# A change to a kernel

A Trainium2 kernel in raw Bass. Each change is traced through the code before it is run; then its result is given, and at the end why.

## The inputs

From the reference program:

~~~python
kernel_name = 'mk_seq_postln_d1_jaxref_r8_d1e1ea'
~~~

The reference program's inputs, by name, type and shape:

~~~text
L0_attn_x: float32 [2, 1024, 256]
L0_attn_wq_w: float32 [256, 256]
L0_attn_wq_b: float32 [256]
L0_attn_wk_w: float32 [64, 256]
L0_attn_wk_b: float32 [64]
L0_attn_wv_w: float32 [64, 256]
L0_attn_wv_b: float32 [64]
L0_attn_cp_w: float32 [256, 256]
L0_attn_cp_b: float32 [256]
L0_ffn_gate_w: float32 [16, 256]
L0_ffn_gate_b: float32 [16]
L0_ffn_w1_shared: float32 [256, 176]
L0_ffn_w2_shared: float32 [176, 256]
L0_ffn_w3_shared: float32 [256, 176]
L0_ffn_w1_routed: float32 [16, 256, 176]
L0_ffn_w2_routed: float32 [16, 176, 256]
L0_ffn_w3_routed: float32 [16, 256, 176]
~~~

## The kernel

This version passes the check below. Parts that the changes do not touch are left out, as marked.

~~~python
from contextlib import ExitStack
import concourse.bass as bass
import numpy as np
from concourse import mybir
F32 = mybir.dt.float32
F32R = mybir.dt.float32r
BF16 = mybir.dt.bfloat16
U16 = mybir.dt.uint16
U32 = mybir.dt.uint32
ALU = mybir.AluOpType
ACT = mybir.ActivationFunctionType
AX_X = mybir.AxisListType.X
P = 128
B, T, C = 2, 1024, 256
NH, G = 16, 4
NKV = NH // G
HD = C // NH
KVW = NKV * HD
KC = C // P
TT = T // P
HALF = 512
NHALF = T // HALF
TH = HALF // P
NE, HID, TOPK = 16, 176, 4
# ... lines 25 to 34 left out
ROWS = len(PAIRS) * HD
MROWS = 2
QROWS = ROWS + MROWS
NSLOT = 3
# ... lines 39 to 45 stand in the diff
REG = B * T + P
META = 3 * TOPK
ROW = C + META
NTILE = 2 * -(-(B * T * TOPK // P + NE) // 2)
# ... lines 50 to 55 left out
NXS, NYS, NSEL, AHEAD = 3, 2, 6, 3
NSCAT = 8
HEADGROUPS = [(b, q, g) for b in range(B) for q in range(NHALF) for g in range(NKV)]
NK = len(HEADGROUPS)
def max_units(q):
    if q:
        return [(i, (h,), c, HALF, c0) for i in range(TH, TT) for h in range(G) for c0, c in ((0, HALF), (HALF, (i + 1) * P - HALF))]
    units = [(0, (0, 1, 2, 3), P, P, 0)] + [(1, (h, h + 1), 2 * P, 2 * P, 0) for h in (0, 2)]
    units += [(i, (h,), (i + 1) * P, HALF, 0) for i in (2, 3) for h in range(G)]
    return units
# ... lines 66 to 75 stand in the diff
def rows_items(b, q):
    items = []
    for s in range(TH + 3):
        for lag, name in ((0, "yT"), (1, "cp"), (2, "ln"), (3, "x1T")):
            if 0 <= s - lag < TH:
# ... lines 81 to 88 stand in the diff
LAND = 2.3
LAND_W = 6.0
def span(kind, item):
    if kind == "xT":
# ... lines 93 to 96 left out
        return 1.8, 0, 0.6
    if kind == "smax":
        q = HEADGROUPS[item[1]][1]
        i, heads, n, _, c0 = max_units(q)[item[2]]
# ... lines 101 to 114 stand in the diff
def weight_units():
    after = {("wA", 0, 3): [("evac", 0)]}
    units = [("wA", 3 * c, min(3 * c + 3, NX)) for c in range(6)]
    units += [("wB", 3 * c, min(3 * c + 3, NX)) for c in range(6)]
    units += [("wU", e) for e in range(10)]
    projected = [("split", B - 1, m, half) for m in range(KC + 1) for half in range(NHALF)] + [("v", B - 1), ("wT", 3)]
    after[("wB", 0, 3)] = projected
    after[("wU", 1)] = [("kload", B - 1, half) for half in range(NHALF)]
    after[("wU", 2)] = [("pv", NK // B - 1, len(exp_steps(1)) - 1)]
    after[("wU", 5)] = [("qload", s) for s in range(NK // 2)]
# ... lines 125 to 134 stand in the diff
        need = []
        if kind == "proj":
            _, b, m, half = item
            need = [("xT", b, KC - 1, half), ("wT", 1)]
            if b:
                need += [("kload", b - 1, half), ("qload", 2 * half), ("qload", 2 * half + 1)]
        elif kind == "v":
            need = [("xT", item[1], KC - 1, NHALF - 1), ("wT", 2)]
        elif kind == "xT" and item[1]:
            need = [("v", item[1] - 1), ("proj", item[1] - 1, KC, 1)]
        elif kind == "split":
            need = [("proj",) + item[1:]]
        elif kind == "kload":
            need = [("split", item[1], 0, item[2])]
            if item[1:] == (0, 0):
                need.append(("split", 0, 1, 0))
        elif kind == "qload":
            s = item[1]
            b, q, g = HEADGROUPS[2 * s]
            need = [("split", b, 1 + g // 2, q)]
            if s >= NSLOT:
                last = 2 * (s - NSLOT) + 1
                need.append(("st", last, len(exp_steps(HEADGROUPS[last][1])) - 1, G - 1))
# ... lines 158 to 163 stand in the diff
                need.append(("mrow", item[1] - 1))
        elif kind == "st":
            _, k, n, h = item
            need = [("mrow", k)]
# ... lines 168 to 170 left out
        elif kind == "pv":
            _, k, n = item
            need = [("st", k, n, G - 1), ("v", HEADGROUPS[k][0])]
            if n == 0 and k:
                need.append(("evac", k - 1))
        elif kind == "evac":
            need = [("pv", item[1], len(exp_steps(HEADGROUPS[item[1]][1])) - 1)]
            if item[1] >= 2:
                need.append(("norm", item[1] - 2))
        elif kind == "norm":
            need = [("evac", item[1])]
# ... lines 182 to 184 left out
        elif kind == "yT":
            _, b, i = item
            need = [("norm", (b * NHALF + i // TH) * NKV + NKV - 1)]
        elif kind == "cp":
            need = [("yT",) + item[1:], ("wT", 3)]
        elif kind == "ln":
            need = [("cp",) + item[1:]]
        elif kind == "x1T":
            need = [("ln",) + item[1:]]
        elif kind == "gate":
            need = [("x1T", item[1], item[2] * TH + TH - 1)]
        elif kind == "route":
            need = [("gate",) + item[1:]]
        elif kind == "rank":
            need = [("route",) + item[1:]]
        elif kind == "list":
            need = [("rank", B - 1, NHALF - 2)]
# ... lines 202 to 204 left out
        if kind in S_KINDS and len(rings["S"]) >= 4:
            at_ = max(at_, rings["S"][-4])
        if kind in T_KINDS and len(rings["T"]) >= 3:
            at_ = max(at_, rings["T"][-3])
        return at_
    def start(item):
        t = ready(item)
# ... lines 212 to 221 stand in the diff
            return max(t, clock["sp"])
        return max(t, clock["pe"])
    def put(item):
        kind = item[0]
        t = start(item)
        pe, act, dve = span(kind, item)
        end = t
# ... lines 229 to 234 left out
        if kind in T_KINDS:
            rings["T"].append(end + HOP)
        if kind in S_KINDS:
            rings["S"].append(end + HOP)
        end += HOP
        if kind in ("split", "cp") or kind == "st" and item[3] == G - 1 and exp_steps(HEADGROUPS[item[1]][1])[item[2]][2]:
            while scatters and max(clock["pool"], scatters[0][0]) + 1.05 <= end + 0.2:
                scatter()
# ... lines 243 to 249 stand in the diff
            clock["sp"] = end = t if item == ("qload", 0) else t + 0.65 * len(PAIRS)
            end += LAND
        elif kind == "mrow":
            clock["sp"] = max(clock["sp"], end) + 0.65
            end = clock["sp"] + LAND - 0.65
        elif kind in ("ln", "gate"):
# ... lines 256 to 261 left out
        at_, item = scatters.pop(0)
        seq.append(item)
        clock["pool"] = max(clock["pool"], at_) + 1.05
    def behind(last):
        busy = clock["pe"]
        if background and (last or clock["sp"] <= busy and len(parts) < 3
# ... lines 268 to 272 left out
            clock["sp"] = max(clock["sp"], clock["pe"]) + (2.6 if u[0] == "wB" else 1.3)
            seq.append(("wload",) + u)
            parts.append((clock["sp"] + LAND_W, u))
        if lows and (last or lows[0][0] <= busy and clock["dve"] <= busy + 0.3):
            u = lows.pop(0)[1]
# ... lines 278 to 285 stand in the diff
                lows.append((clock["act"] + HOP, u))
            else:
                clock["pool"] = max(clock["pool"], clock["act"]) + 1.7
            seq.append(("wsplit",) + u)
        if scatters and (last or max(scatters[0][0], clock["pool"]) <= busy + 1.0):
            scatter()
    exps = [("st", k, n, h) for k, n in STEPS for h in range(G)]
    pvs = [("pv", k, n) for k, n in STEPS]
    loads = []
    for s in range(NK // 2):
        b, q, g = HEADGROUPS[2 * s]
        if g == 0:
            loads.append(("kload", b, q))
# ... lines 299 to 316 stand in the diff
        found = []
        for rank, stream in enumerate(streams):
            if at[rank] == len(stream):
                continue
            item = stream[at[rank]]
            t = start(item)
# ... lines 323 to 329 stand in the diff
                wait = max(wait, 0.3)
            found.append((wait if wait > 0.05 else 0.0, rank))
        return sorted(found)
    def take(rank):
        item = streams[rank][at[rank]]
        at[rank] += 1
        put(item)
        for e, busy in enumerate(span(item[0], item)):
# ... lines 338 to 346 left out
        for item in seq[state[2]:]:
# ... lines 348 to 393 left out
S_NO, T_NO = count(*S_KINDS), count(*T_KINDS)
BEFORE_LATE = {"S": sum(i[0] in S_KINDS for i in SEQ), "T": sum(i[0] in T_KINDS for i in SEQ)}
PV_NO, EVAC_NO = count("pv"), count("evac")
PROJ_NO, CP_NO, LN_NO = count("proj"), count("cp"), count("ln")
SEL_NO = {item: n + 1 for n, item in enumerate(
    i for i in SEQ if i[0] == "st" and i[3] == G - 1 and exp_steps(HEADGROUPS[i[1]][1])[i[2]][2])}
# ... lines 400 to 406 stand in the diff
AORDER = [u for u in WORDER if u[0] != "wB"]
BORDER = [u for u in WORDER if u[0] == "wB"]
def attention_moe(nc, x, wq_w, wq_b, wk_w, wk_b, wv_w, wv_b, cp_w, cp_b, gate_w, gate_b,
                  w1_shared, w2_shared, w3_shared, w1_routed, w2_routed, w3_routed,
                  rot_q, rot_k, expert_of, iota_e, out):
# ... lines 412 to 414 left out
    with ctx:
        def sem(name):
            return ctx.enter_context(nc.semaphore(name))
# ... lines 418 to 420 left out
        def sb(name, shape, dt=F32):
            width = 2 if dt is BF16 else 4
            size = -(-int(np.prod(shape[1:])) * width // 32) * 32
            t = nc.alloc_sbuf_tensor_at(name, shape, dt, offset=place[0])
            place[0] += size
            assert place[0] <= TOP, name
            return t
        ident = sb("ident", [P, P])
        ident_b = sb("ident_b", [P, P], BF16)
        mask_b = sb("mask_b", [P, P], BF16)
        tri_b = sb("tri_b", [P, P], BF16)
        ones_b = sb("ones_b", [P, P], BF16)
        eps_pow = sb("eps_pow", [P, TH])
# ... lines 434 to 437 left out
        gb_b = sb("gb_b", [P, NE])
        iota_b = sb("iota_b", [P, NE])
        regb = sb("regb", [P, NE])
        m128 = sb("m128", [P, NE])
        one16 = sb("one16", [P, NE])
        base = sb("base", [P, NE])
# ... lines 444 to 464 left out
        MX = sb("MX", [P, 2, G, TH])
        M2 = sb("M2", [P, MROWS, G * TH], BF16)
        MT = sb("MT", [MROWS * G * TH, P], BF16)
        st1 = sb("st1", [P, 6])
# ... lines 469 to 474 stand in the diff
        st2 = sb("st2", [P, 2, 6])
        mv2 = sb("mv2", [P, NSHP, 2, 2])
        ve2 = sb("ve2", [P, NSHP, 2])
# ... lines 478 to 494 left out
        weights = place[0]
        wB = sb("wB", [P, NX, C], F32R)
# ... lines 497 to 509 left out
        wq_n = sb("wq_n", [P, KC, C])
        wk_n = sb("wk_n", [KVW, C])
# ... lines 512 to 514 left out
        rq = sb("rq", [P, KC, P])
        rk = sb("rk", [KVW, KVW])
        bq_n = sb("bq_n", [P, KC])
        bk_n = sb("bk_n", [KVW, 1])
# ... lines 519 to 524 left out
        xT = sb("xT", [P, KC, T])
        rest = sb("rest", [P, NREST, HALF])
        kp = sb("kp", [KVW, 3, T], BF16)
        KS = [sb("KS0", [QROWS, NKV, T], BF16)]
        V = [sb("V0", [P, TT, NKV, 2 * HD])]
# ... lines 530 to 538 left out
        yT = sb("yT", [P, 2, KC, P])
# ... lines 540 to 543 left out
        x1T = sb("x1T", [P, KC, HALF])
# ... lines 545 to 553 left out
        psY = pb("psY", [P, 2, HALF], F32, moe)
        moe.close()
        att = ExitStack()
        psS = pb("psS", [P, 4, HALF], F32, att)
# ... lines 558 to 569 stand in the diff
        s_T = sem("s_T")
        s_Tfree = sem("s_Tfree")
        s_part1 = sem("s_part1")
        s_part2 = sem("s_part2")
        s_part3 = sem("s_part3")
        s_kload = [[sem(f"s_kload{b}_{h}") for h in range(NHALF)] for b in range(B)]
        s_qload = [sem(f"s_qload{i}") for i in range(NSLOT)]
        s_m2 = sem("s_m2")
        s_mrow = sem("s_mrow")
        s_res = sem("s_res")
        s_diag = sem("s_diag")
        s_pv = sem("s_pv")
# ... lines 582 to 587 stand in the diff
        s_slot = sem("s_slot")
        s_scat = [sem(f"s_scat{i}") for i in range(GROUPS)]
        s_dve = sem("s_dve")
# ... lines 591 to 630 left out
        x1 = x1row[:, :, 0:C]
        ID, WT, DT = slice(C, C + TOPK), slice(C + TOPK, C + 2 * TOPK), slice(C + 2 * TOPK, ROW)
        def tile_of(b, i):
            return b * TT + i
# ... lines 635 to 648 left out
        @block.sync
        def _(sp):
            def xload(b, half):
                t0 = b * T + half * HALF
# ... lines 653 to 670 stand in the diff
            def queries_part(s, part):
                b, q, g = HEADGROUPS[2 * s]
                m = g // 2
                sp.wait_ge((s_part1, s_part2, s_part3)[part], PROJ_NO[("proj", b, 1 + m, q)])
# ... lines 675 to 678 left out
            def load_weights(u):
# ... lines 680 to 688 left out
                if u[0] == "wA":
                    parts = [(wA_raw[:, :, 1, :], slice(0, KA))]
                else:
                    parts = [(wB_raw[0:KB, :, :], slice(KA, HID)), (wB_raw[KB2:KB2 + KB, :, :], slice(KA, HID))]
# ... lines 693 to 715 left out
            def run(item):
# ... lines 717 to 723 left out
                elif kind == "qload":
                    s = item[1]
                    if s >= NSLOT:
                        last = 2 * (s - NSLOT) + 1
                        sp.wait_ge(s_T, T_NO[("st", last, len(exp_steps(HEADGROUPS[last][1])) - 1, G - 1)])
# ... lines 729 to 733 left out
                        xload(1, 1)
                    if s == 3:
                        sp.wait_ge(s_const, CONSTS)
                        sp.dma_start(xs_dram[NE * REG:NE * REG + NE * P, :].rearrange("(m p) c -> p m c", p=P),
# ... lines 738 to 744 stand in the diff
                elif kind == "wload":
                    freed(item[1:])
                    load_weights(item[1:])
            for item in SEQ:
# ... lines 749 to 752 left out
            sp.wait_ge(s_S, S_NO[LASTCP])
            for u in LASTU[4:]:
                load_weights(u)
            def pads(e0):
                if e0 == 0:
                    sp.wait_ge(s_bi, 1)
                _, rows = nc.values_load_multi_w_load_instructions(
# ... lines 760 to 763 left out
            sp.wait_ge(s_S, S_NO[LASTGATE])
            sp.wait_ge(s_Sfree, S_NO[("list", 0)])
# ... lines 766 to 768 left out
            for n in range(NRP):
# ... lines 770 to 773 left out
                if n % 2 == 0:
                    _, rows = nc.values_load_multi_w_load_instructions(
# ... lines 776 to 797 left out
        def _(pool):
            chain = [0]
            def link(ins):
                chain[0] += 1
                ins.then_inc(s_pool, 1)
                pool.wait_ge(s_pool, chain[0])
            for m in (ident, ident_b, mask_b, padrow):
                nc.gpsimd.memset(m[:, :], 0.0).then_inc(s_const, 1)
            for m in (tri_b, ones_b):
                nc.gpsimd.memset(m[:, :], 1.0).then_inc(s_const, 1)
            pool.wait_ge(s_const, 6)
            for m in (ident, ident_b):
                nc.gpsimd.affine_select(out=m[:, :], in_=m[:, :], compare_op=ALU.not_equal, fill=1.0, base=0,
                                        pattern=[[-1, P]], channel_multiplier=1).then_inc(s_const, 1)
            nc.gpsimd.affine_select(out=mask_b[:, :], in_=mask_b[:, :], compare_op=ALU.is_ge, fill=NEG, base=0,
                                    pattern=[[-1, P]], channel_multiplier=1).then_inc(s_const, 1)
            nc.gpsimd.affine_select(out=tri_b[:, :], in_=tri_b[:, :], compare_op=ALU.is_ge, fill=0.0, base=-1,
                                    pattern=[[1, P]], channel_multiplier=-1).then_inc(s_const, 1)
            nc.gpsimd.memset(eps_pow[:, :], -0.5).then_inc(s_const, 1)
            nc.gpsimd.memset(padrow[:, ID], -1.0).then_inc(s_const, 1)
            pool.dma_start(cp_n[:, :, :], cp_w.rearrange("(m p) c -> p m c", p=P)).then_inc(s_wload2, 16)
            pool.dma_start(cpb_b[:, :], cp_b.partition_broadcast(P)).then_inc(s_wload2, 16)
            pool.dma_start(gb_b[:, :], gate_b.partition_broadcast(P)).then_inc(s_wload2, 16)
            pool.dma_start(iota_b[:, :], iota_e.partition_broadcast(P)).then_inc(s_wload2, 16)
            nc.gpsimd.iota(x1row[:, :, DT], pattern=[[P * TOPK, NT], [1, TOPK]], base=-FAR, channel_multiplier=TOPK,
                           allow_small_or_imprecise_dtypes=True).then_inc(s_const, 1)
            nc.gpsimd.iota(jcol[:, :], pattern=[[0, 1]], base=0, channel_multiplier=1,
# ... lines 825 to 830 stand in the diff
                if n == 0:
                    pool.wait_ge(s_slot, h + 1)
                    pool.wait_ge(s_const, CONSTS)
# ... lines 834 to 837 left out
            def run(item):
                kind = item[0]
                if kind == "split":
                    _, b, m, half = item
                    n = PROJ_NO[("proj", b, m, half)] - 1
                    rows = KVW if m == 0 else P
                    part = (kp if m == 0 else qp[:, m - 1, :, :])[:, :, half * HALF:(half + 1) * HALF]
                    pool.wait_ge(s_part2, n + 1)
                    nc.gpsimd.tensor_tensor(part[:, 2, :], rest[0:rows, n % NREST, :], part[:, 1, :], ALU.subtract).then_inc(s_part3, 1)
                elif kind == "norm":
                    b, i = divmod(item[1], NHALF * NKV)
                    if item[1] == 0:
                        pool.wait_ge(s_wload2, 16 * WLOADS2)
                    if i == 0:
                        pool.wait_ge(s_T, T_NO[("xT", b, KC - 1, NHALF - 1)])
                    row = x1[:, tile_of(b, i), :]
                    nc.gpsimd.tensor_tensor(row, row, cpb_b[:, :], ALU.add).then_inc(s_res, 1)
                elif item in SEL_NO:
                    _, k, n, _ = item
                    pool.wait_ge(s_Tfree, T_NO[item])
                    blk = prob[:, (PV_NO[("pv", k, n)] - 1) % NPROB, :, 0:P]
                    nc.gpsimd.affine_select(out=blk, in_=blk, compare_op=ALU.is_ge, fill=0.0, base=0,
                                            pattern=[[0, G], [1, P]], channel_multiplier=-1).then_inc(s_diag, 1)
# ... lines 861 to 867 stand in the diff
                    nc.gpsimd.memset(wB_raw[:, :, :], 0.0).then_inc(s_wzero, 1)
                elif kind == "wsplit":
                    u = item[1:]
                    if u[0] == "wB":
# ... lines 872 to 874 left out
                    nc.gpsimd.tensor_tensor(lo, raw, hi.bitcast(F32), ALU.subtract).then_inc(s_wlo, 1)
# ... lines 876 to 883 left out
            def choose(n):
# ... lines 885 to 893 left out
                nc.gpsimd.tensor_scalar(dst[:, j, :], prs[:, j, :, 1, 0], float(FAR), None, ALU.add).then_inc(s_sel, 1)
# ... lines 895 to 905 left out
            for n in range(NRP):
# ... lines 907 to 909 left out
                if NSCAT + n < TH * TOPK:
                    scatter_rows(B - 1, NHALF - 1, NSCAT + n)
            for n in range(NSHP):
                pool.wait_ge(s_var2, n + 1)
# ... lines 914 to 922 stand in the diff
                kind = item[0]
                if kind in T_KINDS:
                    ps = psR2 if item in LATE else psT[:, (T_NO[item] - 1) % 3, :]
                if kind == "st":
# ... lines 927 to 931 left out
                    act.wait_ge(s_T, T_NO[item])
                    nc.scalar.activation(prob[:, step % NPROB, h, 0:HALF - c0], ps[:, 0:HALF - c0], ACT.Exp).then_inc(s_Tfree, 1)
                elif kind == "evac":
                    k = item[1]
                    if k >= 2:
                        act.wait_ge(s_S, S_NO[("norm", k - 2)])
                    act.wait_ge(s_pv, PV_NO[("pv", k, len(exp_steps(HEADGROUPS[k][1])) - 1)])
                    nc.scalar.copy(O[:, k % 2, :], psO[:, :]).then_inc(s_evac, 1)
                elif kind == "wT":
                    act.wait_ge(s_T, T_NO[item])
                    if item[1] == 0:
                        nc.scalar.copy(wqT[:, :, :], ps.rearrange("p (k o) -> p k o", k=KC)).then_inc(s_Tfree, 1)
# ... lines 944 to 961 left out
                elif kind == "proj":
                    _, b, m, half = item
                    rows = KVW if m == 0 else P
                    part = (kp if m == 0 else qp[:, m - 1, :, :])[:, :, half * HALF:(half + 1) * HALF]
                    bias = bk[:, 0:1] if m == 0 else bq[:, m - 1:m]
# ... lines 967 to 972 left out
                    act.wait_ge(s_S, S_NO[item])
                    nc.scalar.activation(part[:, 0, :], psS[0:rows, (S_NO[item] - 1) % 4, 0:HALF], ACT.Identity,
                                         bias=bias).then_inc(s_part1, 1)
                elif kind == "split":
                    _, b, m, half = item
                    n = PROJ_NO[("proj", b, m, half)] - 1
                    rows = KVW if m == 0 else P
                    part = (kp if m == 0 else qp[:, m - 1, :, :])[:, :, half * HALF:(half + 1) * HALF]
                    act.wait_ge(s_Sfree, S_NO[("proj", b, m, half)])
                    nc.scalar.copy(part[:, 1, :], rest[0:rows, n % NREST, :]).then_inc(s_part2, 1)
# ... lines 983 to 988 stand in the diff
                    if h and i % TH == 0:
                        act.wait_ge(s_S, S_NO[("gate",) + divmod(h - 1, NHALF)])
                    act.wait_ge(s_T, T_NO[item])
                    nc.scalar.copy(x1T[:, :, (i % TH) * P:(i % TH + 1) * P],
                                   ps[:, 0:C].rearrange("p (k t) -> p k t", k=KC)).then_inc(s_Tfree, 1)
                elif kind == "route":
                    _, b, q = item
                    act.wait_ge(s_Sfree, S_NO[("gate", b, q)])
                    nc.scalar.activation(lg[:, :, :], lg[:, :, :], ACT.Tanh, scale=0.5).then_inc(s_th, 1)
                elif kind == "wsplit":
                    u = item[1:]
                    act.wait_ge(s_w[u], 16 * loads_of(u))
                    if u[0] == "wB":
# ... lines 1002 to 1004 left out
                        nc.scalar.copy(wB[0:KB2, u[1]:u[2], :], wB_raw[0:KB2, u[1]:u[2], :]).then_inc(s_whi, 1)
                    else:
                        hi, lo, raw = weight_part(u)
                        nc.scalar.copy(hi, raw).then_inc(s_whi, 1)
# ... lines 1009 to 1036 left out
            def scaled(m):
# ... lines 1038 to 1044 left out
                nc.scalar.activation(ys[:, n % NYS, 0, :], psY[:, 0, 0:C], ACT.Identity,
                                     scale=prs[:, n % NSEL, 0, 0, 0:1]).then_inc(s_y0, 1)
            act.wait_ge(s_pv, len(PV_NO))
            for i in range(-2, NPAIR + 2):
# ... lines 1049 to 1062 left out
                for u in LAST_AT.get(i, ()):
                    act.wait_ge(s_w[u], 32)
                    hi, lo, raw = weight_part(u)
                    nc.scalar.copy(hi, raw).then_inc(s_whi2, 1)
            for n in range(NSHP):
                act.wait_ge(s_shift, n + 1)
                for t in range(2):
                    row = x1[:, 2 * n + t, :]
                    nc.scalar.activation(row, sum_bank(n) if t else row, ACT.Identity, scale=rs2[:, n, t:t + 1],
                                         bias=sh2[:, n, t:t + 1]).then_inc(s_norm2, 1)
        @block.vector
        def _(dve):
            chain = [0]
            def link(ins):
# ... lines 1077 to 1092 stand in the diff
                    dve.wait_ge(s_S, S_NO[item])
# ... lines 1094 to 1099 stand in the diff
                    rows = KVW if m == 0 else P
                    part = (kp if m == 0 else qp[:, m - 1, :, :])[:, :, half * HALF:(half + 1) * HALF]
                    bias = bk[:, 0:1] if m == 0 else bq[:, m - 1:m]
# ... lines 1103 to 1105 left out
                    nc.vector.scalar_tensor_tensor(out=rest[0:rows, n % NREST, :], in0=ps[0:rows, 0:HALF], scalar=bias,
                                                   in1=part[:, 0, :], op0=ALU.add, op1=ALU.subtract).then_inc(s_Sfree, 1)
                elif kind == "v":
                    b = item[1]
                    nc.vector.tensor_tensor(V[b][:, :, :, 0:HD], ps[:, 0:HALF].rearrange("p (i v d) -> p i v d", i=TT, v=NKV),
                                            bv_b[:, :].rearrange("p (v d) -> p v d", v=NKV).unsqueeze(1)
                                            .to_broadcast([P, TT, NKV, HD]), ALU.add).then_inc(s_Sfree, 1)
                elif kind == "smax":
# ... lines 1114 to 1119 left out
                    nc.vector.tensor_reduce(out=MX[:, c0 // HALF, heads[0]:heads[-1] + 1, i - TH * q], in_=src, op=ALU.max,
                                            axis=AX_X).then_inc(s_Sfree, 1)
                    if n == len(max_units(q)) - 1:
                        dve.wait_ge(s_Sfree, S_NO[item])
                        mx = MX[:, 0, :, :].rearrange("p h i -> p (h i)")
                        if q:
                            link(nc.vector.tensor_tensor(mx, mx, MX[:, 1, :, :].rearrange("p h i -> p (h i)"), ALU.max))
# ... lines 1127 to 1137 stand in the diff
                    if g == 0 and k >= 2 * NKV:
                        dve.wait_ge(s_T, T_NO[("yT", b - 1, q * TH + TH - 1)])
                    if k:
                        dve.wait_ge(s_Sfree, S_NO[("norm", k - 1)])
# ... lines 1142 to 1144 left out
                    nc.vector.tensor_tensor(y[q][:, :, g * KVW:(g + 1) * KVW].rearrange("p i (h d) -> p i h d", h=G),
                                            ps[:, :, :, 0:HD], rc4.to_broadcast([P, TH, G, HD]), ALU.mult).then_inc(s_Sfree, 1)
                elif kind == "cp":
                    _, b, i = item
                    n = CP_NO[item] - 1
                    if n >= 3:
                        dve.wait_ge(s_x1, n - 2)
                    dve.wait_ge(s_res, b * TT + i + 1)
                    nc.vector.tensor_tensor(r[:, n % 3, :], ps[:, 0:C], x1[:, tile_of(b, i), :], ALU.add).then_inc(s_Sfree, 1)
                    dve.wait_ge(s_Sfree, S_NO[item])
# ... lines 1155 to 1166 stand in the diff
                    _, b, q = item
                    h = b * NHALF + q
                    t0 = tile_of(b, q * TH)
                    tiles = slice(t0, t0 + TH)
# ... lines 1171 to 1326 left out
            def token_sums(n):
# ... lines 1328 to 1339 left out
                nc.vector.tensor_scalar(ve2[:, n, :], mv2[:, n, :, 1], EPS, None, ALU.add).then_inc(s_var2, 1)
            def shifts(n):
                dve.wait_ge(s_rstd2, n + 1)
                nc.vector.scalar_tensor_tensor(out=sh2[:, n, :], in0=mv2[:, n, :, 0], scalar=-1.0, in1=rs2[:, n, :],
                                               op0=ALU.mult, op1=ALU.mult).then_inc(s_shift, 1)
# ... lines 1345 to 1348 left out
                if n:
                    shifts(n - 1)
            shifts(NSHP - 1)
# ... lines 1352 to 1358 stand in the diff
                    ps = psR if kind in S_KINDS else psR2
                    if kind in S_KINDS:
                        pe.wait_ge(s_Sfree, S_NO[item] - 1)
                    else:
                        pe.wait_ge(s_Tfree, T_NO[item] - 1)
                elif kind in S_KINDS:
                    if S_NO[item] > 4:
                        pe.wait_ge(s_Sfree, S_NO[item] - 4)
                    ps = psS[:, (S_NO[item] - 1) % 4, :]
                elif kind in T_KINDS:
                    if T_NO[item] > 3:
                        pe.wait_ge(s_Tfree, T_NO[item] - 3)
                    ps = psT[:, (T_NO[item] - 1) % 3, :]
                if kind == "st":
# ... lines 1373 to 1375 left out
                    if (n, h) == (0, 0):
                        pe.wait_ge(s_mrow, 16 * (k + 1))
                    mm(ps[:, 0:HALF - c0], KS[b][:, g, j * P:(j + 1) * P],
                       QS[:, QAT[(k // 2) % NSLOT], g % 2 * G + h, c0:HALF], start=True, stop=True).then_inc(s_T, 1)
                elif kind == "pv":
# ... lines 1381 to 1385 left out
                    st = ("st", k, n, G - 1)
# ... lines 1387 to 1395 left out
                elif kind == "smax":
# ... lines 1397 to 1404 left out
                    for e, h in enumerate(heads):
# ... lines 1406 to 1408 left out
                        if masked:
                            d = e * dist + cols - P
                            last = mm(ps[:, d:d + P], ident_b[:, :], mask_b[:, :], start=False, stop=True)
                    last.then_inc(s_S, 1)
# ... lines 1413 to 1419 stand in the diff
                    for i in range(TH):
                        last = nc.tensor.transpose(ps[:, i * P:(i + 1) * P], O[:, k % 2, i * P:(i + 1) * P], ident[:, :])
                    last.then_inc(s_S, 1)
# ... lines 1423 to 1434 stand in the diff
                            mm(ps[:, o + m:o + m + 1], rq[:, m, :], bq_n[:, m:m + 1], start=True, stop=True)
                        last = mm(ps[0:KVW, o + KC:o + KC + 1], rk[:, :], bk_n[:, :], start=True, stop=True)
                    elif item[1] == 2:
                        pe.wait_ge(s_wload1, 16 * WLOADS1)
# ... lines 1439 to 1442 left out
                    else:
                        pe.wait_ge(s_wload2, 16 * WLOADS2)
# ... lines 1445 to 1448 left out
                    last.then_inc(s_T, 1)
                elif kind == "xT":
                    _, b, k, half = item
                    pe.wait_ge(s_x[b][half], 16)
                    for i in range(TH):
                        last = nc.tensor.transpose(ps[:, i * P:(i + 1) * P],
                                                   x1[:, tile_of(b, half * TH + i), k * P:(k + 1) * P], ident[:, :])
                    last.then_inc(s_T, 1)
                elif kind == "proj":
                    _, b, m, half = item
                    rows = KVW if m == 0 else P
                    wT = wkT if m == 0 else wqT[:, :, (m - 1) * P:m * P]
                    pe.wait_ge(s_Tfree, T_NO[("xT", b, KC - 1, half)])
                    for k in range(KC):
                        last = mm(ps[0:rows, 0:HALF], wT[:, k, :],
                                  xT[:, k, half * HALF:(half + 1) * HALF], start=(k == 0), stop=(k == KC - 1))
                    last.then_inc(s_S, 1)
                elif kind == "v":
                    pe.wait_ge(s_Tfree, T_NO[("xT", item[1], KC - 1, NHALF - 1)])
                    if item[1] == 0:
                        pe.wait_ge(s_Tfree, T_NO[("wT", 2)])
# ... lines 1470 to 1473 left out
                    last.then_inc(s_S, 1)
                elif kind == "yT":
                    _, b, i = item
                    k = (b * NHALF + i // TH) * NKV + NKV - 1
                    pe.wait_ge(s_Sfree, S_NO[("norm", k)])
                    for k in range(KC):
                        last = nc.tensor.transpose(ps[:, k * P:(k + 1) * P], y[i // TH][:, i % TH, k * P:(k + 1) * P], ident[:, :])
                    last.then_inc(s_T, 1)
                elif kind == "cp":
                    _, b, i = item
                    pe.wait_ge(s_Tfree, max(T_NO[("yT", b, i)], T_NO[("wT", 3)]))
# ... lines 1485 to 1541 left out
            def up(m):
# ... lines 1543 to 1561 left out
                for t in range(2):
                    e = expert(m, t)
                    parts = [(a, k, n) for a, n in ((xh, 0), (xh, 1), (xl, 0)) for k in range(KC)]
# ... lines 1565 to 1616 left out
    half = HD // 2
# ... lines 1618 to 1632 left out
def kernel(**inputs):
# ... lines 1634 to 1639 left out
    for name, a in [(n, _np.ascontiguousarray(inputs[n])) for n in _INS] + shape_constants():
# ... lines 1641 to 1643 left out
        args.append(nc.dram_tensor(f"in_{name}_dram", a.shape, _mybir.dt.from_np(a.dtype), kind="ExternalInput").ap())
    args.append(nc.dram_tensor("out_0_dram", (B * T, C), _mybir.dt.float32, kind="ExternalOutput").ap())
# ... lines 1646 to 1648 left out
~~~

## The check

Each version is built for the chip and then run in the instruction-level simulator with its race detector on. The run must end, and the outputs must be finite and agree with the reference within bounds. A version can fail by a data race, a semaphore race, a deadlock, NaN or inf, wrong values, a read of memory that it has not written, or a refusal by the build. The simulator fills memory that was never written with NaN and refuses most reads of bytes that still belong to an earlier tile. The race detector takes semaphore waits and drains, with what follows from them, as order. Queue order serves between TensorE's matmuls and transposes, except in the row-tile case below; on another engine it does not order a compute instruction's write after an earlier compute instruction's read, whatever the distance. It also counts as data races, when nothing orders them, two engines on one PSUM bank and 32-partition quadrant, reads included; two matmuls from different row tiles of one tiling mode into one bank and quadrant; and two Pool instructions in which different Q7 cores both read or both write the same 16 partitions, the cores being counted from each operand's start partition. A wait on an engine's compute instruction covers its earlier compute instructions. Most reads of SBUF or PSUM bytes last written under another tensor's name are refused, padding included.

## Change 1, to the kernel above

~~~diff
--- before.py
+++ after.py
@@ -39,7 +39,8 @@
 NPROB = 3
 assert NHALF * NKV == TT
 NREST = 4
-WLOADS, WLOADS1, WLOADS2 = 7, 3, 4
+WLOADQ, WLOADK, WLOADS1, WLOADS2 = 2, 5, 3, 4
+WARM = 9
 NT = B * TT
 NX = NE + 1
 KA, KB, KB2 = P, HID - P, 64
@@ -66,10 +67,9 @@
 def exp_steps(q):
     return [(j, max(0, P * (j - TH * q)), j >= TH * q) for j in range(TH * (q + 1))]
 def first_items(b):
-    items = [("xT", b, k, 0) for k in range(KC)] + [("proj", b, 0, 0), ("proj", b, 1, 0)]
-    items += [("xT", b, k, 1) for k in range(KC)]
-    if b == 0:
-        items = [("wT", 0), ("wT", 1)] + items + [("wT", 2)]
+    weights = [("wT", 0), ("wT", 1)] if b == 0 else []
+    items = [("xT", b, k, 0) for k in range(KC)] + weights + [("proj", b, 0, 0), ("proj", b, 1, 0)]
+    items += [("xT", b, k, 1) for k in range(KC)] + ([("wT", 2)] if b == 0 else [])
     return items + [("v", b), ("proj", b, 2, 0)]
 def later_items(b):
     return [("proj", b, m, 1) for m in range(KC + 1)] + ([("wT", 3)] if b == 0 else [])
@@ -81,8 +81,8 @@
                 items.append((name, b, q * TH + s - lag))
     items += [("gate", b, q), ("route", b, q), ("rank", b, q)]
     return items + ([("list", 0)] if (b, q) == (B - 1, NHALF - 2) else [])
-S_KINDS = ("proj", "v", "smax", "mrow", "norm", "cp", "gate", "rank", "list")
-T_KINDS = ("wT", "xT", "st", "yT", "x1T")
+S_KINDS = ("proj", "v", "smax", "norm", "cp", "gate", "rank", "list")
+T_KINDS = ("wT", "xT", "st", "mrow", "yT", "x1T")
 STEPS = [(k, n) for k, (_, q, _) in enumerate(HEADGROUPS) for n in range(len(exp_steps(q)))]
 STEP_NO = {s: n for n, s in enumerate(STEPS)}
 HOP = 0.2
@@ -101,14 +101,14 @@
         extra = 0.7 if item[2] == len(max_units(q)) - 1 else 0
         return len(heads) * (n / 2400 + (0.062 if c0 + n == (i + 1) * P else 0.009)), 0, (len(heads) * n + 65) / 960 + extra
     if kind == "mrow":
-        return 0.15, 0, 0.3
+        return 0.15, 0.17, 0
     if kind in ("st", "pv"):
         n = HALF - exp_steps(HEADGROUPS[item[1]][1])[item[2]][1]
         return (n / 2400 + 0.003, n / 1200 + 0.05, 0) if kind == "st" else (n / 600 + 0.145, 0, 0)
     if kind == "rank":
         return 0.5, 0, 1.6 if item[1:] != (B - 1, NHALF - 2) else 5.6
-    return {"wT": (1.5, 0.7, 0), "split": (0, 0.51, 0), "evac": (0, 0.48, 0), "norm": (0.44, 0, 0.65), "yT": (0.22, 0.27, 0),
-            "cp": (0.86, 0, 1.2), "ln": (0, 0, 0.35), "x1T": (0.22, 0.27, 0), "gate": (1.76, 0, 0.25),
+    return {"wT": (1.0, 0.6, 0), "split": (0, 0.51, 0), "evac": (0, 0.48, 0), "norm": (0.44, 0, 0.65), "yT": (0.22, 0.27, 0),
+            "cp": (0.86, 0, 1.2), "ln": (0, 0.36, 0), "x1T": (0.22, 0.27, 0), "gate": (1.76, 0, 0.25),
             "route": (0, 0.26, 3.4), "list": (0.25, 0, 0.75), "kload": (0, 0, 0), "qload": (0, 0, 0)}[kind]
 def last_exp(k):
     return ("st", k, len(exp_steps(HEADGROUPS[k][1])) - 1, G - 1)
@@ -125,10 +125,10 @@
     after[("wU", 7)] = [("pv", 11, len(exp_steps(HEADGROUPS[11][1])) - 1)]
     after[("wU", 9)] = [("pv", 13, len(exp_steps(HEADGROUPS[13][1])) - 1)]
     return [(u, after.get(u, [])) for u in units]
-def plan(pace=6.0, far=4.0, slack=0.2, width=3):
+def plan(pace=2.0, far=3.0, slack=0.4, width=4):
     seq, done = [], {}
     background, parts, lows, scatters = weight_units(), [], [], []
-    clock = {"pe": 8.0, "act": 8.0, "dve": 10.0, "sp": 8.0, "pool": 8.0}
+    clock = {"pe": 5.5, "act": 6.0, "dve": 5.0, "sp": 4.0, "pool": 10.0}
     rings = {"T": [], "S": []}
     def ready(item):
         kind = item[0]
@@ -158,6 +158,8 @@
         elif kind == "smax":
             b, q, _ = HEADGROUPS[item[1]]
             need = [("kload", b, q), ("qload", item[1] // 2)]
+            if item[1] and item[2] == len(max_units(q)) - 1:
+                need.append(("mrow", item[1] - 1))
         elif kind == "mrow":
             need = [("smax", item[1], len(max_units(HEADGROUPS[item[1]][1])) - 1)]
             if item[1]:
@@ -212,10 +214,8 @@
         if t is None:
             return None
         kind = item[0]
-        if kind in ("split", "evac"):
+        if kind in ("split", "evac", "ln"):
             return max(t, clock["act"])
-        if kind == "ln":
-            return max(t, clock["dve"])
         if kind == "route":
             return max(t, clock["dve"] - 0.4)
         if kind in ("kload", "qload"):
@@ -243,7 +243,7 @@
         if kind == "split":
             clock["pool"] = end = max(clock["pool"], end) + 1.2
         elif kind == "cp":
-            clock["pool"] = end = max(clock["pool"], end) + 0.65
+            clock["pool"] = end = max(clock["pool"], end) + 1.0
         elif kind == "st" and item[3] == G - 1 and exp_steps(HEADGROUPS[item[1]][1])[item[2]][2]:
             clock["pool"] = end = max(clock["pool"], end) + 0.75
         elif kind in ("kload", "qload"):
@@ -278,8 +278,8 @@
             clock["dve"] = max(clock["dve"], busy) + 1.43
             seq.append(("wlow",) + u)
         if parts and not (parts[0][1][0] == "wB" and lows) and (
-                last or parts[0][0] <= busy and clock["act"] <= busy + 0.3
-                and (parts[0][1][0] == "wB" or clock["pool"] <= busy)):
+                last or parts[0][0] <= busy and clock["act"] <= busy + 1.2
+                and (parts[0][1][0] == "wB" or clock["pool"] <= busy + 0.8)):
             u = parts.pop(0)[1]
             clock["act"] = max(clock["act"], busy) + (1.6 if u[0] == "wB" else 0.8)
             if u[0] == "wB":
@@ -299,18 +299,17 @@
         loads.append(("qload", s))
     ahead = first_items(0)
     for k in range(NK):
-        if k == 2:
-            ahead += later_items(0)
-        ahead += [("smax", k, n) for n in range(len(max_units(HEADGROUPS[k][1])))] + [("mrow", k)]
-    prep = first_items(1) + later_items(1)
+        ahead += [("smax", k, n) for n in range(len(max_units(HEADGROUPS[k][1])))]
+    prep = later_items(0) + first_items(1) + later_items(1)
     splits = [("split",) + i[1:] for i in ahead + prep if i[0] == "proj"]
     evacs = [("evac", k) for k in range(NK)]
+    mrows = [("mrow", k) for k in range(NK)]
     norms, rows = [], []
     for k, (b, q, g) in enumerate(HEADGROUPS):
         norms.append(("norm", k))
         if g == NKV - 1:
             rows += rows_items(b, q) if k < NK - 1 else []
-    streams = [splits, loads, evacs, ahead, pvs, norms, rows, prep, exps]
+    streams = [splits, loads, evacs, mrows, ahead, pvs, norms, rows, prep, exps]
     at = [0] * len(streams)
     left = [sum(span(i[0], i)[e] for stream in streams for i in stream) for e in range(3)]
     def choices():
@@ -323,7 +322,7 @@
             if t is None:
                 continue
             wait = max(0.0, t - clock["pe"])
-            for engine, kinds in (("act", ("split", "evac")), ("dve", ("ln", "route"))):
+            for engine, kinds in (("act", ("split", "evac", "ln")), ("dve", ("route",))):
                 if item[0] in kinds:
                     wait = max(0.0, ready(item) - max(clock[engine], clock["pe"]))
             if stream is ahead and at[-1] < len(exps) and clock["dve"] - clock["pe"] > pace:
@@ -400,7 +399,8 @@
 LASTCP, LASTGATE = ("cp", B - 1, TT - 1), ("gate", B - 1, NHALF - 1)
 LAST_AT = {0: LASTU[0:2], 1: LASTU[2:4], 3: LASTU[4:6], 4: LASTU[6:]}
 BASE, TOP = 16512, 229344
-CONSTS = 15
+CONSTS, MASKS = 15, 10
+ONES_PAIR = 1.00194549560546875
 QAT = (1, 2, 0)
 BOUNDED = "counted on the chip from 16 experts and 80 tiles"
 WORDER = [i[1:] for i in SEQ if i[0] == "wsplit"]
@@ -469,6 +469,7 @@
         mv1 = sb("mv1", [P, 3, 2])
         ve1 = sb("ve1", [P, 3, 1])
         rs1 = sb("rs1", [P, 3, 1])
+        sh1 = sb("sh1", [P, 3, 1])
         eqs = sb("eqs", [P, NSEL, 2, TOPK])
         prs = sb("prs", [P, NSEL, 2, 2, TOPK])
         dst = sb("dst", [P, NSEL, 2], U32)
@@ -558,12 +559,13 @@
         psT = pb("psT", [P, 3, HALF], F32, att)
         psO = pb("psO", [P, HALF], F32, att)
         att.close()
-        s_wload = sem("s_wload")
+        s_wq = sem("s_wq")
+        s_wk = sem("s_wk")
         s_wload1 = sem("s_wload1")
         s_const = sem("s_const")
         s_wload2 = sem("s_wload2")
         s_bias = sem("s_bias")
-        s_ones = sem("s_ones")
+        s_ones = [sem(f"s_ones{b}") for b in range(B)]
         s_x = [[sem(f"s_xload{b}_{h}") for h in range(NHALF)] for b in range(B)]
         s_S = sem("s_S")
         s_Sfree = sem("s_Sfree")
@@ -582,6 +584,7 @@
         s_evac = sem("s_evac")
         s_var = sem("s_var")
         s_rstd = sem("s_rstd")
+        s_rs1 = sem("s_rs1")
         s_x1 = sem("s_x1")
         s_th = sem("s_th")
         s_pick = sem("s_pick")
@@ -653,18 +656,17 @@
                 i0 = b * TT + half * TH
                 sp.dma_start(x1[:, i0:i0 + TH, :],
                              x[t0:t0 + HALF, :].rearrange("(i p) c -> p i c", p=P)).then_inc(s_x[b][half], 16)
-            sp.dma_start(wq_n[:, :, :], wq_w.rearrange("(m p) c -> p m c", p=P)).then_inc(s_wload, 16)
-            sp.dma_start(rq[:, :, :], rot_q.rearrange("(m p) c -> p m c", p=P)).then_inc(s_wload, 16)
             xload(0, 0)
-            for m in range(KC):
-                sp.dma_start(bq_n[:, m:m + 1], wq_b[m * P:(m + 1) * P].rearrange("(p a) -> p a", a=1)).then_inc(s_wload, 16)
+            sp.dma_start(bk_n[:, :], wk_b.rearrange("(p a) -> p a", a=1)).then_inc(s_wk, 16)
+            sp.dma_start(wq_n[:, :, :], wq_w.rearrange("(m p) c -> p m c", p=P)).then_inc(s_wq, 16)
+            sp.dma_start(rq[:, :, :], rot_q.rearrange("(m p) c -> p m c", p=P)).then_inc(s_wq, 16)
             xload(0, 1)
             sp.dma_start(wv_n[:, :], wv_w).then_inc(s_wload1, 16)
             def keys_part(b, half, part):
                 c = slice(half * HALF, (half + 1) * HALF)
                 sp.wait_ge((s_part1, s_part2, s_part3)[part], PROJ_NO[("proj", b, 0, half)])
                 if (part, half) == (0, 0):
-                    sp.wait_ge(s_ones, b + 1)
+                    sp.wait_ge(s_ones[b], 2)
                 for a, pair in enumerate(PAIRS):
                     if pair[1] == part:
                         sp.dma_start(KS[b][a * HD:(a + 1) * HD, :, c], kp[:, part, c]).then_inc(s_kload[b][half], 16)
@@ -738,7 +740,7 @@
                                      padrow[:, :].unsqueeze(1).to_broadcast([P, NE, ROW])).then_inc(s_pad, 16)
                 elif kind == "mrow":
                     k = item[1]
-                    sp.wait_ge(s_Sfree, S_NO[item])
+                    sp.wait_ge(s_Tfree, T_NO[item])
                     g = HEADGROUPS[k][2]
                     sp.dma_start(QS[ROWS:QROWS, QAT[(k // 2) % NSLOT], g % 2 * G:(g % 2 + 1) * G, :]
                                  .rearrange("s h (i t) -> s (h i) t", t=P), MT[:, :]).then_inc(s_mrow, 16)
@@ -825,6 +827,8 @@
                            allow_small_or_imprecise_dtypes=True).then_inc(s_const, 1)
             nc.gpsimd.iota(j128[:, :], pattern=[[0, 1]], base=0, channel_multiplier=P,
                            allow_small_or_imprecise_dtypes=True).then_inc(s_const, 1)
+            nc.gpsimd.memset(KS[1][:, :, :].bitcast(F32), ONES_PAIR).then_inc(s_ones[1], 1)
+            nc.gpsimd.memset(V[1][:, :, :, HD:2 * HD], 1.0).then_inc(s_ones[1], 1)
             def scatter_rows(b, q, n):
                 h = b * NHALF + q
                 i, k = divmod(n, TOPK)
@@ -861,7 +865,10 @@
                 elif kind == "cp":
                     n = CP_NO[item] - 1
                     pool.wait_ge(s_var, n + 1)
-                    nc.gpsimd.tensor_tensor(rs1[:, n % 3, :], ve1[:, n % 3, :], eps_pow[:, 0:1], ALU.pow).then_inc(s_rstd, 1)
+                    nc.gpsimd.tensor_tensor(rs1[:, n % 3, :], ve1[:, n % 3, :], eps_pow[:, 0:1], ALU.pow).then_inc(s_rs1, 1)
+                    pool.wait_ge(s_rs1, n + 1)
+                    nc.gpsimd.tensor_scalar(sh1[:, n % 3, :], mv1[:, n % 3, 0:1], rs1[:, n % 3, 0:1], -1.0,
+                                            ALU.mult, ALU.mult).then_inc(s_rstd, 1)
                 elif kind == "wzero":
                     pool.wait_ge(s_part3, len(PROJ_NO))
                     pool.wait_ge(s_Sfree, max(S_NO[("v", B - 1)], S_NO[("proj", B - 1, KC, 1)]))
@@ -914,9 +921,10 @@
                 nc.gpsimd.tensor_tensor(rs2[:, n, :], ve2[:, n, :], eps_pow[:, 0:2], ALU.pow).then_inc(s_rstd2, 1)
         @block.scalar
         def _(act):
-            act.dma_start(wk_n[:, :], wk_w).then_inc(s_wload, 16)
-            act.dma_start(rk[:, :], rot_k).then_inc(s_wload, 16)
-            act.dma_start(bk_n[:, :], wk_b.rearrange("(p a) -> p a", a=1)).then_inc(s_wload, 16)
+            for m in range(KC):
+                act.dma_start(bq_n[:, m:m + 1], wq_b[m * P:(m + 1) * P].rearrange("(p a) -> p a", a=1)).then_inc(s_wk, 16)
+            act.dma_start(wk_n[:, :], wk_w).then_inc(s_wk, 16)
+            act.dma_start(rk[:, :], rot_k).then_inc(s_wk, 16)
             act.dma_start(gw_n[:, :], gate_w).then_inc(s_wload1, 16)
             act.dma_start(bv_b[:, :], wv_b.partition_broadcast(P)).then_inc(s_wload1, 16)
             def run(item):
@@ -983,6 +991,18 @@
                 elif kind == "yT":
                     act.wait_ge(s_T, T_NO[item])
                     nc.scalar.copy(yT[:, item[2] % 2, :, :], ps[:, 0:C].rearrange("p (k t) -> p k t", k=KC)).then_inc(s_Tfree, 1)
+                elif kind == "ln":
+                    _, b, i = item
+                    n = LN_NO[item] - 1
+                    act.wait_ge(s_rstd, n + 1)
+                    nc.scalar.activation(x1[:, tile_of(b, i), :], r[:, n % 3, :], ACT.Identity, scale=rs1[:, n % 3, 0:1],
+                                         bias=sh1[:, n % 3, 0:1]).then_inc(s_x1, 1)
+                elif kind == "mrow":
+                    k = item[1]
+                    if k:
+                        act.wait_ge(s_mrow, 16 * k)
+                    act.wait_ge(s_T, T_NO[item])
+                    nc.scalar.copy(MT[:, :], ps[0:MROWS * G * TH, :].bitcast(BF16)[:, 0:P]).then_inc(s_Tfree, 1)
                 elif kind == "x1T":
                     _, b, i = item
                     h = b * NHALF + i // TH
@@ -1077,16 +1097,10 @@
                 chain[0] += 1
                 ins.then_inc(s_dve, 1)
                 dve.wait_ge(s_dve, chain[0])
-            for b in range(B):
-                nc.vector.memset(KS[b][:, :, :], 1.0).then_inc(s_ones, 1)
-                link(nc.vector.memset(V[b][:, :, :, HD:2 * HD], 1.0))
+            nc.vector.memset(KS[0][:, :, :].bitcast(F32), ONES_PAIR).then_inc(s_ones[0], 1)
+            nc.vector.memset(V[0][:, :, :, HD:2 * HD], 1.0).then_inc(s_ones[0], 1)
             nc.vector.memset(one16[:, :], 1.0)
             nc.vector.memset(nu[:, :], 0.0)
-            dve.wait_ge(s_wload2, 16 * WLOADS2)
-            nc.vector.tensor_scalar(m128[:, :], iota_b[:, :], float(P), None, ALU.mult)
-            nc.vector.tensor_scalar(base[:, :], iota_b[:, :], float(REG), None, ALU.mult)
-            nc.vector.tensor_scalar(regb[:, :], iota_b[:, :], float(REG), None, ALU.mult)
-            link(nc.vector.tensor_scalar(gb_b[:, :], gb_b[:, :], 0.5, None, ALU.add))
             def run(item):
                 kind = item[0]
                 if kind in S_KINDS:
@@ -1094,6 +1108,14 @@
                     ps = psR if item in LATE else psS[:, (S_NO[item] - 1) % 4, :]
                 if item == ("v", 0):
                     dve.wait_ge(s_wload1, 16 * WLOADS1)
+                    dve.wait_ge(s_ones[0], 2)
+                    dve.wait_ge(s_wload2, 16 * WLOADS2)
+                    nc.vector.tensor_scalar(m128[:, :], iota_b[:, :], float(P), None, ALU.mult)
+                    nc.vector.tensor_scalar(base[:, :], iota_b[:, :], float(REG), None, ALU.mult)
+                    nc.vector.tensor_scalar(regb[:, :], iota_b[:, :], float(REG), None, ALU.mult)
+                    link(nc.vector.tensor_scalar(gb_b[:, :], gb_b[:, :], 0.5, None, ALU.add))
+                elif item == ("v", 1):
+                    dve.wait_ge(s_ones[1], 2)
                 if kind == "proj":
                     _, b, m, half = item
                     n = PROJ_NO[item] - 1
@@ -1127,11 +1149,6 @@
                         link(nc.vector.tensor_scalar(M2[:, 0, :], mx, -1.0, None, ALU.mult))
                         nc.vector.scalar_tensor_tensor(out=M2[:, 1, :], in0=mx, scalar=-1.0, in1=M2[:, 0, :],
                                                        op0=ALU.mult, op1=ALU.subtract).then_inc(s_m2, 1)
-                elif kind == "mrow":
-                    k = item[1]
-                    if k:
-                        dve.wait_ge(s_mrow, 16 * k)
-                    nc.vector.tensor_copy(MT[:, :], ps[0:MROWS * G * TH, :].bitcast(BF16)[:, 0:P]).then_inc(s_Sfree, 1)
                 elif kind == "norm":
                     k = item[1]
                     b, q, g = HEADGROUPS[k]
@@ -1155,12 +1172,6 @@
                     link(nc.vector.bn_stats(st1[:, :], r[:, n % 3, :]))
                     link(nc.vector.bn_aggr(mv1[:, n % 3, :], st1[:, :]))
                     nc.vector.tensor_scalar(ve1[:, n % 3, :], mv1[:, n % 3, 1:2], EPS, None, ALU.add).then_inc(s_var, 1)
-                elif kind == "ln":
-                    _, b, i = item
-                    n = LN_NO[item] - 1
-                    dve.wait_ge(s_rstd, n + 1)
-                    nc.vector.tensor_scalar(x1[:, tile_of(b, i), :], r[:, n % 3, :], mv1[:, n % 3, 0:1], rs1[:, n % 3, 0:1],
-                                            ALU.subtract, ALU.mult).then_inc(s_x1, 1)
                 elif kind == "gate":
                     nc.vector.tensor_copy(lg[:, :, :], ps[:, 0:TH * NE].rearrange("p (i e) -> p i e", i=TH)).then_inc(s_Sfree, 1)
                 elif kind == "route":
@@ -1352,7 +1363,10 @@
         @block.tensor
         def _(pe):
             mm = nc.tensor.matmul
-            pe.wait_ge(s_const, CONSTS)
+            pe.wait_ge(s_const, 6)
+            for n in range(WARM):
+                mm(psS[:, 0, :], ones_b[:, :], ones_b[:, :].unsqueeze(1).to_broadcast([P, HALF // P, P]), start=True, stop=True)
+            pe.wait_ge(s_const, MASKS)
             def run(item):
                 kind = item[0]
                 if item in LATE and kind in S_KINDS + T_KINDS:
@@ -1413,7 +1427,7 @@
                 elif kind == "mrow":
                     pe.wait_ge(s_m2, item[1] + 1)
                     nc.tensor.transpose(ps[0:MROWS * G * TH, :].bitcast(BF16)[:, 0:P], M2[:, :, :].rearrange("p s r -> p (s r)"),
-                                        ident_b[:, :]).then_inc(s_S, 1)
+                                        ident_b[:, :]).then_inc(s_T, 1)
                 elif kind == "norm":
                     k = item[1]
                     pe.wait_ge(s_evac, k + 1)
@@ -1423,12 +1437,13 @@
                 elif kind == "wT":
                     o = KC * KVW
                     if item[1] == 0:
-                        pe.wait_ge(s_wload, 16 * WLOADS)
+                        pe.wait_ge(s_wq, 16 * WLOADQ)
                         for k in range(KC):
                             for m in range(KC):
                                 last = mm(ps[:, k * C + m * P:k * C + (m + 1) * P], wq_n[:, m, k * P:(k + 1) * P],
                                           rq[:, m, :], start=True, stop=True)
                     elif item[1] == 1:
+                        pe.wait_ge(s_wk, 16 * WLOADK)
                         for k in range(KC):
                             mm(ps[:, k * KVW:(k + 1) * KVW], wk_n[:, k * P:(k + 1) * P], rk[:, :], start=True, stop=True)
                         for m in range(KC):
~~~

### Trace

1. The diff, hunk by hunk.
 - Constants: `WLOADQ, WLOADK = 2, 5` and `WARM = 9`.
 - `first_items(0)`: `xT` of half 0 now precedes `wT` 0 and 1.
 - `mrow` moves from S_KINDS to T_KINDS.
 - Planner: new spans, needs, clocks and an `mrows` stream; `later_items(0)` moves into `prep`.
 - `MASKS = 10` and `ONES_PAIR`; new `sh1` [P,3,1].
 - Semaphores: `s_wq`, `s_wk`, a list `s_ones[b]`, and `s_rs1`.
 - sync: loads reordered, `s_ones[b]` waited to 2, `mrow` DMA waits on `s_Tfree`.
 - Pool: memsets of `KS[1]` and `V[1]`; `cp` adds `sh1`.
 - scalar: loads moved, new `ln` and `mrow`.
 - vector: memsets for b=0 only, iota/gate preparation moved to `("v", 0)`, `mrow` and `ln` removed.
 - tensor: waits of 6 then MASKS around nine warm matmuls; `mrow` increments `s_T`; `wT` waits split.

2. Constants on Pool. Four memsets and two memsets give 6; affine_select on `ident`, `ident_b`, `mask_b`, `tri_b` gives 10; `eps_pow` 11, padrow ID 12, three iotas 15. So MASKS = 10 covers exactly the masks and identities that TensorE reads, and 6 covers `ones_b`. The numbers 10 and 15 match the constants, and 6 the literal wait.

3. Do the warm matmuls collide with anything? They write `psS[:, 0, :]`, 4×128 = 512 fp32 columns, one bank. The next writer is the first S item, also TensorE, in queue order. The vector reader waits `s_S >= 1`, incremented by the later matmul. Closed by `dve.wait_ge(s_S, S_NO[item])`.

4. Weight loads. `s_wq` receives `wq_n` and `rq`: 32 = 16·WLOADQ. `s_wk` receives `bk_n`, two `bq_n`, `wk_n`, `rk`: 80 = 16·WLOADK. `wT` 1 also reads `rq`, covered by the wait in `wT` 0, which still precedes it on TensorE. Both totals agree.

5. The order of `first_items(0)`. With KC = 2 the stream is xT(0,0,0), xT(0,1,0), wT 0, wT 1, proj(0,0,0), proj(0,1,0), and so on. One stream keeps its order, and no other T item can come before it, since `st`, `mrow`, `yT` and `x1T` depend on projections, and `wT` 3 and the `xT` of batch 1 stand behind projections in `prep`. So T_NO is 1 and 2 for the two xT, 3 for wT 0, 4 for wT 1. Formerly it was wT 0 = 1, wT 1 = 2, then xT = 3 and 4.

6. Does proj still wait for its weights? `proj` reads `wT = wkT if m == 0 else wqT[...]` and its only own wait is `pe.wait_ge(s_Tfree, T_NO[("xT", b, KC - 1, half)])`. For proj(0,0,0) that was `s_Tfree >= 4`, which covered both weight evacuations. Now it is `s_Tfree >= 2`, which covers only the two xT evacuations. `wqT` is written by `nc.scalar.copy(wqT...).then_inc(s_Tfree, 1)`, the third increment, and the copies of `wT` 1 come with the fourth.

7. Could an earlier TensorE wait supply the missing order? The ring wait for T_NO 4 is `pe.wait_ge(s_Tfree, 4 - 3)`, value 1. The ring wait for S items needs S_NO above 4, and proj(0,0,0) has S_NO 1. `s_wq`, `s_wk`, `s_x` and `s_const` are signalled by DMAs or Pool, not by the evacuation. The printed proj branch is whole, from its unpacking to `last.then_inc(s_S, 1)`. Nothing orders the read of `wkT` after the write.

8. Would timing hide it? TensorE finishes the `wT` 1 matmuls and goes straight to proj, while the evacuation can only begin after `s_T >= 4`. The matmul therefore reads around or before the copy. proj(0,1,0) has the same wait value 2 and reads `wqT` from increment 3, also uncovered. The engines run independent streams ordered only by semaphores, as the Trainium skill's architecture overview states. The unordered pair exists on every schedule. The bytes may also be unwritten at that moment, so a read of memory that it has not written could be reported.

9. The ones value. bf16 1.0 is 0x3F80, and the fp32 word 0x3F803F80 is 1 + (2^14 − 2^7)/2^23 = 1.0019378662109375. `ONES_PAIR` is 1.00194549560546875 = 1 + (2^14 − 2^6)/2^23, word 0x3F803FC0. The low half 0x3FC0 is 1.5, so even key columns of rows ROWS:QROWS hold 1.5. The `kload` DMAs write rows `a * HD:(a + 1) * HD` only. The scores of even keys then subtract 1.5 times the max and odd keys 1.0 times, which does not cancel in the softmax. This is a second, independent fault, of values.

10. `mrow` on scalar. TensorE increments `s_T`, scalar waits `s_T` at T_NO, copies to `MT` after `s_mrow >= 16*k`, and increments `s_Tfree`; sync waits the same number. `M2` is rewritten for k+1 by vector behind `dve.wait_ge(s_S, S_NO[item])` for the last `smax` of k+1. The `smax` need on `mrow` k−1 shows the intended order.

11. `ln` on scalar. Pool writes `rs1`, waits `s_rs1 >= n+1`, then writes `sh1` = −mean·rstd with `s_rstd`. Scalar waits `s_rstd >= n+1`, which covers both. Vector reuses `r` and `mv1` slot n%3 after `s_x1 >= n-2`, so the readers of slot n−3 are finished. The formula scale·r + sh1 matches.

12. Vector `v` 0 waits `s_wload2` before `iota_b` and `gb_b`, and `s_ones[0] >= 2` before rewriting V. `v` 1 waits `s_ones[1] >= 2` for Pool's memsets. These hold.

13. Ranking. The missing wait in front of proj(0,0,0) is met at the first projection and is certain whatever the schedule. The 1.5 in the ones rows would only show as wrong values at the end. The forecast is a data race on `wkT`/`wqT` between the scalar copy and the TensorE matmul; a read of memory that it has not written is the nearest alternative report.

Verdict before the run: it fails with a data race (chance of passing: 2 in 100).

### Result

The version failed with a data race.

~~~text
RaceCondition: Single-core race (core 0)
WRITE(wqT_130) without proper synchronization with prior op READ(wqT_130) which is PE instruction #29, but this WRITE is only synchronized with PE instructions through #21.
Prior Instruction I-6924 :  PE Matmult wait:S[s_Tfree]>=2 out=[dt.float32@psS_set+512:[[2048, 128], [1, 512]]] in=[dt.float32@xT_135_set:[[2048, 128], [1, 512]], dt.float32@wqT_130_set:[[512, 128], [1, 128]]] start_tensor_calc=True stop_tensor_calc=False tile_size=(128, 128) tile_position=(0, 0) 
Current Instruction I-2481 : ACT TensorCopy wait:S[s_T]>=3 out=[dt.float32@wqT_130_set:[[512, 128], [1, 512]]] in=[dt.float32@psT_set+1024:[[1536, 128], [1, 512]]]  update:S[s_Tfree]++1
~~~

## Trying a fix

Step 6 found it: PE #29 is `proj(0,1,0)`, waiting only `s_Tfree>=2`; the ACT write of `wqT` waits `s_T>=3` and is T item 3. All projections need `wT` 1, item 4. Step 9's separate 1.5 in `ONES_PAIR` is mended too.

~~~diff
--- before.py
+++ after.py
@@ -401,5 +401,5 @@
 BASE, TOP = 16512, 229344
 CONSTS, MASKS = 15, 10
-ONES_PAIR = 1.00194549560546875
+ONES_PAIR = 1.0019378662109375
 QAT = (1, 2, 0)
 BOUNDED = "counted on the chip from 16 experts and 80 tiles"
@@ -1474,5 +1474,5 @@
                     rows = KVW if m == 0 else P
                     wT = wkT if m == 0 else wqT[:, :, (m - 1) * P:m * P]
-                    pe.wait_ge(s_Tfree, T_NO[("xT", b, KC - 1, half)])
+                    pe.wait_ge(s_Tfree, max(T_NO[("xT", b, KC - 1, half)], T_NO[("wT", 1)]))
                     for k in range(KC):
                         last = mm(ps[0:rows, 0:HALF], wT[:, k, :],
~~~

Waiting for 4 puts both weight evacuations before the first projection, and through `s_S` before the readers of `bq` and `bk`. Neither evacuation depends on a projection, so no cycle arises. The new constant is 1 + 127/65536, word 0x3F803F80, two bf16 ones. No count or space changes. The remaining risk is a hidden fault in the moved `mrow` or `ln`, whose printed waits appear sufficient, or in left-out lines. Chance of passing: 80 in 100.

The patched version passed the check.

The run confirms that the two edits together pass the check; it tested neither alone, and the patched version was not run on a chip. The wait cures the race and keeps the new item order. It gives up only the start of `proj(0,0,0)` before the evacuation of `wT` 1, which that item needs. A further wait in the `proj` branch for `m == 0`, the first in the order, would do as well. "All projections need `wT` 1" and the `bq`/`bk` remark rest on left-out lines: the printed matmul for `m` of 1 or 2 reads `wqT`, from `wT` 0.

## Why change 1 failed

Engines synchronize only through semaphores, by the Trainium skill's architecture overview, so a wait for a count covers only the increments up to it and what is ordered before them. Before the change the number of the last `xT` item of half 0 was above those of `wT` 0 and 1, and the projection's one wait covered both weight evacuations by position alone. A chip would be harmed too: the matmul can read weights not yet written. The same gap on `wkT` in `proj(0,0,0)` is likely real but not named.

The trace in hindsight. The forecast of the trace was right. Steps 5 to 7 decided it, and they hold. Step 13 says the fault "is met at the first projection"; the report names the second one, on `wqT`, since scalar's `wT` 0 copy precedes its `wT` 1 copy. Step 9's arithmetic recounts: 16320 is 0x3FC0, bf16 1.5, against 16256, 0x3F80. The patched version mends that too, but no run had the wrong constant as its only fault. Step 6 leaned on left-out lines, for the `wT` 1 copies.

To carry over. When work items are reordered on one counting semaphore, recompute every wait taken from an item's number and list which other producers it used to cover by being later in the order.
